# Expert bias moved from a one-hot matmul on the tensor engine to per-expert broadcast loads and a GpSimd add, with new metadata and handshakes in the expert block loop

A Trainium2 kernel in raw Bass, reviewed for correctness before it was run.

## The reference

~~~python
import numpy as np
import jax
import jax.numpy as jnp
def _softmax(x, axis=-1):
    return jax.nn.softmax(x, axis=axis)
def _gelu(x):
    return jax.nn.gelu(x, approximate=True)
def _silu(x):
    return jax.nn.silu(x)
def _sigmoid(x):
    return jax.nn.sigmoid(x)
def _layernorm(x, axis=-1, eps=1e-05):
    m = jnp.mean(x, axis=axis, keepdims=True)
    v = jnp.var(x, axis=axis, keepdims=True)
    return (x - m) / jnp.sqrt(v + eps)
def _scatter_add(tgt, idx, src, axis=0):
    return tgt.at[idx].add(src)
def _segment_sum(src, seg, n):
    return jax.ops.segment_sum(src, seg, n)
kernel_name = 'mk_adaln_ffn_d1_seqx_r4_1ecc4f'
def setup_inputs(seed: int=0):
    np.random.seed(seed)
    _w = jnp.asarray
    def _rec_inputs():
        import jax
        import jax.numpy as jnp
        _rk = jax.random.key(seed)
        x = 7.22e-05 + 1 * jax.random.normal(jax.random.fold_in(_rk, 1), (8, 256, 1024), jnp.float32)
        _lenS = 256 - jax.random.randint(jax.random.fold_in(_rk, 7), (8,), 0, max(1, 256 // 4) + 1, jnp.int32)
        _lenS2 = 256 - jax.random.randint(jax.random.fold_in(_rk, 8), (8,), 0, max(1, 256 // 4) + 1, jnp.int32)
        itok_B_2_6 = jax.random.randint(jax.random.fold_in(_rk, 11), (8,), 2, 7, jnp.int32)
        return (x, itok_B_2_6)
    x, itok_B_2_6 = _rec_inputs()
    def _L0_cond_setup():
        import jax, jax.numpy as jnp
        import numpy as np
        B, N, H, F = (4, 128, 1024, 2752)
        L, R, RANK = (1, 16, 16)
        SCALE = 0.5
        key = jax.random.key(seed)
        ks = jax.random.split(key, 12)
        nrm = lambda k, shape, fan: jax.random.normal(k, shape, jnp.float32) * fan ** (-0.5)
        inp = {'x': jax.random.normal(ks[0], (B, N, H), jnp.float32), 'W_gate': nrm(ks[1], (F, H), H), 'W_up': nrm(ks[2], (F, H), H), 'W_down': nrm(ks[3], (H, F), F), 'A_gate': nrm(ks[4], (L, R, RANK, H), H), 'B_gate': nrm(ks[5], (L, R, F, RANK), RANK), 'A_up': nrm(ks[6], (L, R, RANK, H), H), 'B_up': nrm(ks[7], (L, R, F, RANK), RANK), 'A_down': nrm(ks[8], (L, R, RANK, F), F), 'B_down': nrm(ks[9], (L, R, H, RANK), RANK), 'lora_indices': jax.random.randint(ks[10], (B,), 0, R), 'layer_idx': 0}
        return inp
    _L0_cond_all = _L0_cond_setup()
    _L0_cond_in = {k: v for k, v in _L0_cond_all.items() if k in ('W_gate', 'W_up', 'W_down', 'A_gate', 'B_gate', 'A_up', 'B_up', 'A_down', 'B_down')}
    del _L0_cond_all
    def _L0_ffn_setup():
        import jax, jax.numpy as jnp
        import numpy as np
        TOP_K = 2
        key = jax.random.key(seed)
        k0, k1, k2 = jax.random.split(key, 3)
        B, S, D, H, E = (4, 512, 1024, 1024, 8)
        sc = 1.0 / np.sqrt(D).astype(np.float32)
        x = jax.random.normal(k0, (B, S, D), dtype=jnp.float32)
        W_gate = jax.random.normal(k1, (D, E), dtype=jnp.float32) * sc
        b_gate = jnp.zeros((E,), dtype=jnp.float32)
        W_e = jax.random.normal(k2, (E, D, H), dtype=jnp.float32) * sc
        b_e = jnp.zeros((E, H), dtype=jnp.float32)
        return {'x': x, 'W_gate': W_gate, 'b_gate': b_gate, 'W_e': W_e, 'b_e': b_e}
    _L0_ffn_all = _L0_ffn_setup()
    _L0_ffn_in = {k: v for k, v in _L0_ffn_all.items() if k in ('W_gate', 'b_gate', 'W_e', 'b_e')}
    del _L0_ffn_all
    return {'x': x, 'itok_B_2_6': itok_B_2_6, 'L0_cond_W_gate': _L0_cond_in['W_gate'], 'L0_cond_W_up': _L0_cond_in['W_up'], 'L0_cond_W_down': _L0_cond_in['W_down'], 'L0_cond_A_gate': _L0_cond_in['A_gate'], 'L0_cond_B_gate': _L0_cond_in['B_gate'], 'L0_cond_A_up': _L0_cond_in['A_up'], 'L0_cond_B_up': _L0_cond_in['B_up'], 'L0_cond_A_down': _L0_cond_in['A_down'], 'L0_cond_B_down': _L0_cond_in['B_down'], 'L0_ffn_W_gate': _L0_ffn_in['W_gate'], 'L0_ffn_b_gate': _L0_ffn_in['b_gate'], 'L0_ffn_W_e': _L0_ffn_in['W_e'], 'L0_ffn_b_e': _L0_ffn_in['b_e']}
def reference(x, itok_B_2_6, L0_cond_W_gate, L0_cond_W_up, L0_cond_W_down, L0_cond_A_gate, L0_cond_B_gate, L0_cond_A_up, L0_cond_B_up, L0_cond_A_down, L0_cond_B_down, L0_ffn_W_gate, L0_ffn_b_gate, L0_ffn_W_e, L0_ffn_b_e):
    import jax
    import jax.numpy as jnp
    def _L0_cond_ref(x, W_gate, W_up, W_down, A_gate, B_gate, A_up, B_up, A_down, B_down, lora_indices, layer_idx):
        import jax, jax.numpy as jnp
        import numpy as np
        B, N, H, F = (4, 128, 1024, 2752)
        L, R, RANK = (1, 16, 16)
        SCALE = 0.5
        def lora_add(base, inp, A, B):
            Ab = A[layer_idx][lora_indices]
            Bb = B[layer_idx][lora_indices]
            t = jnp.einsum('bri,bni->bnr', Ab, inp)
            return base + jnp.einsum('bor,bnr->bno', Bb, t) * SCALE
        gate = lora_add(jnp.einsum('bnh,fh->bnf', x, W_gate), x, A_gate, B_gate)
        up = lora_add(jnp.einsum('bnh,fh->bnf', x, W_up), x, A_up, B_up)
        act = jax.nn.silu(gate) * up
        down = lora_add(jnp.einsum('bnf,hf->bnh', act, W_down), act, A_down, B_down)
        return down
    def _L0_ffn_ref(x, W_gate, b_gate, W_e, b_e):
        import jax, jax.numpy as jnp
        import numpy as np
        TOP_K = 2
        logits = x @ W_gate + b_gate
        _, top_idx = jax.lax.top_k(logits, TOP_K)
        y_all = jax.nn.relu(jnp.einsum('bsd,edh->bseh', x, W_e) + b_e)
        y = jnp.take_along_axis(y_all, top_idx[..., None], axis=2)
        return y.mean(axis=2)
    x = x + _L0_ffn_ref(_L0_cond_ref(x, L0_cond_W_gate, L0_cond_W_up, L0_cond_W_down, L0_cond_A_gate, L0_cond_B_gate, L0_cond_A_up, L0_cond_B_up, L0_cond_A_down, L0_cond_B_down, itok_B_2_6, 0), L0_ffn_W_gate, L0_ffn_b_gate, L0_ffn_W_e, L0_ffn_b_e)
    return x
_drawn_inputs = setup_inputs
def setup_inputs(seed=0):
    import zlib
    import numpy as np
    out = dict(_drawn_inputs(seed))
    spreads = {'L0_ffn_b_gate': (0.0, 0.1), 'L0_ffn_b_e': (0.0, 0.1)}
    factors = {}
    for name, (base, spread) in spreads.items():
        noise = np.random.default_rng([zlib.crc32(name.encode()), seed]).standard_normal(out[name].shape)
        drawn = base * np.exp(spread * noise) if base else spread * noise
        out[name] = jnp.asarray(drawn.astype(out[name].dtype))
    for name, factor in factors.items():
        out[name] = (out[name] * factor).astype(out[name].dtype)
    return out
~~~

## The kernel before

This version passed the check below.

Parts that the change does not touch are left out, as marked.

~~~python
from contextlib import ExitStack
import concourse.bass as bass
from concourse import mybir
F32 = mybir.dt.float32
F32R = mybir.dt.float32r
BF16 = mybir.dt.bfloat16
I32 = mybir.dt.int32
U32 = mybir.dt.uint32
ALU = mybir.AluOpType
ACT = mybir.ActivationFunctionType
AX = mybir.AxisListType
T = 2048
H = 1024
F = 2752
NG = 4
NC = 22
NU = 65
S2 = 43
NE = 8
NB = 39
NBP = 40
RW = 3
XAT = [S2 + 4, S2 + 7, S2 + 10, S2 + 13]
EARLY = {(0, 0): S2 + 3, (0, 1): S2 + 5, (0, 2): S2 + 7, (0, 3): S2 + 9, (0, 4): S2 + 15, (0, 5): S2 + 16,
# ... lines 25 to 54 left out
def build(nc, xp, xn, wp, agu, bgu, bdn, itok, wgt, wgb, bg, we, be, cst_f, cst_i, ident_d, ut_d, out):
    pieces = piece_list()
    at = {p: i for i, p in enumerate(pieces)}
    LT = [(12 + t, h, t % 2) for h in range(2) for t in range(4)]
    LT_AT = {(q, h): m for m, (q, h, _) in enumerate(LT)}
    NP = len(pieces)
    ctx = ExitStack()
    with ctx:
        def sb(name, shape, dt):
            return ctx.enter_context(nc.sbuf_tensor(name, shape, dt))
        def sem(name):
            return ctx.enter_context(nc.semaphore(name))
        XO, AO = 0, 8192
        BO = AO + 21 * 1024 + 512
        LO = BO + 2 * 512
        LA = 38 * 32 + 96
        RN = LO + 2 * LA
        R = sb("R", [128, RN], F32R)
        ring = sb("ring", [128, RW * 2048], F32R)
        TT = sb("TT", [96, 3, 512], F32R)
        raw = sb("raw", [128, RW, 1024], F32)
        braw = sb("braw", [96, 2, 512], F32)
        araw = sb("araw", [128, 2, 608], F32)
        ybuf = sb("ybuf", [128, 4, 1024], F32)
        sbuf2 = sb("sbuf2", [128, 4, 512], F32)
        ytp = sb("ytp", [128, 1024], F32)
        ident = sb("ident", [128, 128], F32)
        ut = sb("ut", [128, 256], BF16)
        cf = sb("cf", [128, 352], F32)
        ci = sb("ci", [128, 32], F32)
        wg_s = sb("wg_s", [128, 8, 8], F32)
        bg_s = sb("bg_s", [128, 8], F32)
        Lp = sb("Lp", [128, 2, 4, 8], F32)
        Lg = sb("Lg", [128, 16, 8], F32)
        mx = sb("mx", [128, 16, 8], F32)
        mi = sb("mi", [128, 16, 8], U32)
        lorai = sb("lorai", [128, 8], I32)
        loraf = sb("loraf", [128, 8], F32)
        idx_a = sb("idx_a", [128, 8], U32)
        idx_b = sb("idx_b", [128, 8, NC], U32)
        idx_d = sb("idx_d", [128, 8, 2], U32)
        gidx = sb("gidx", [128, NBP], U32)
        sidx = sb("sidx", [128, NBP], U32)
        meta = sb("meta", [128, 128], I32)
        oE = sb("oE", [128, NBP], F32R)
        msk = sb("msk", [128, 16, 8], BF16)
        oh = sb("oh", [128, 2, 16, 8], BF16)
        posi = sb("posi", [128, 3, 32], U32)
        PS = ctx.enter_context(nc.psum_tensor("PS", [128, 8, 512], F32))
        def x_t(part, k):
            return R[:, XO + part * 4096 + k * 512: XO + part * 4096 + (k + 1) * 512]
        def act_t(c, part):
            o = AO + c * 1024 + part * 512
            return R[:, o:o + 512]
        def b_t(slot):
            return R[0:96, BO + slot * 512: BO + (slot + 1) * 512]
        def a_t(b):
# ... lines 112 to 133 left out
        s_ya, s_yd = sem("s_ya"), sem("s_yd")
        s_yst = sem("s_yst")
        s_lt, s_lc, s_lg, s_L = sem("s_lt"), sem("s_lc"), sem("s_lg"), sem("s_L")
        s_wb = [sem("s_wb0"), sem("s_wb1")]
        s_lm = sem("s_lm")
        s_x0 = sem("s_x0")
        s_v = sem("s_v")
        s_m = sem("s_m")
        s_rk = sem("s_rk")
        s_oe, s_pos, s_ob = sem("s_oe"), sem("s_pos"), sem("s_ob")
        s_f, s_f0, s_f1 = sem("s_f"), sem("s_f0"), sem("s_f1")
        s_oh, s_pm, s_meta = sem("s_oh"), sem("s_pm"), sem("s_meta")
        s_b0, s_bd, s_bias = sem("s_b0"), sem("s_bd"), sem("s_bias")
        s_gd = [sem(f"s_gd{i}") for i in range(3)]
        s_tp, s_tc, s_tlo = sem("s_tp"), sem("s_tc"), sem("s_tlo")
        s_blk, s_zr, s_sc = sem("s_blk"), sem("s_zr"), sem("s_sc")
        y_d = nc.dram_tensor("y_scratch", (T, H), F32).ap()
        tok1 = cf[:, 0:16]
        io8 = cf[:, 16:24]
        io40 = cf[:, 24:64]
        thr = cf[:, 64:80]
        tri = cf[:, 80:208]
        io128 = cf[:, 208:336]
        dump = cf[:, 336:337]
        ecol = cf[:, 337:338]
        cB = ci[:, 0:22]
        cD = ci[:, 22:24]
        block = ctx.enter_context(nc.Block())
        def logit_unit(o):
            return 2 * (o // 3)
        @block.sync
        def _(sp):
            def load(i):
                kind, a, b = pieces[i]
                if i >= RW:
                    sp.wait_ge(s_lo, i - RW + 1)
                if kind == "x":
                    src = xp[a * 4 + b]
                elif kind == "w":
                    src = wp[b]
                else:
                    src = we[a, b]
                sp.dma_start(raw[:, i % RW, :], src).then_inc(s_raw[i % RW], 16)
            def wb_before(n):
                g, s = divmod(n, 16)
                if s < 2:
                    return "w", g, 55 + s
                return "w", g + 1, logit_unit(4 * (s - 2) + 3) + 7
            def load_wb(n):
                if n >= 2:
                    sp.wait_ge(s_lm, 4 * (n - 1))
                sp.dma_start(ytp[:, (n % 2) * 512:(n % 2) * 512 + 512],
                             wgb[n % 16].partition_broadcast(128)).then_inc(s_wb[n % 2], 16)
            sp.dma_start(raw[:, 0, 0:512], wp[0][:, 0:512]).then_inc(s_w0, 16)
            load(1)
            sp.dma_start(raw[:, 0, 512:1024], wp[0][:, 512:1024]).then_inc(s_raw[0], 16)
            sp.dma_start(lorai[:, :], itok.partition_broadcast(128)).then_inc(s_c, 16)
            sp.dma_start(ci[:, :], cst_i).then_inc(s_c, 16)
            load(2)
            for dst, src in ((ident[:, :], ident_d), (ut[:, :], ut_d), (cf[:, :], cst_f), (wg_s[:, :, :], wgt),
                             (bg_s[:, :], bg.partition_broadcast(128))):
                sp.dma_start(dst, src).then_inc(s_cb, 16)
            wb = {}
            for n in range(48):
                wb.setdefault(at[wb_before(n)], []).append(n)
            for i in range(RW, len(pieces)):
                for n in wb.get(i, ()):
                    load_wb(n)
                load(i)
        pool = Jobs()
        def ioa(ap):
            return bass.IndirectOffsetOnAxis(ap=ap, axis=0)
        def gather_a(e, g):
            if g == 0:
                e.wait_ge(s_idx, 3)
            else:
                e.wait_ge(s_ll, 2 * g)
            for b in range(2):
                e.indirect_dma_start(out=araw[:, b, :], out_offset=None, in_=agu,
                                     in_offset=ioa(idx_a[:, 2 * g + b:2 * g + b + 1])).then_inc(s_ar, 16)
        def gather_b(e, g, i):
            n = g * 26 + i
            if n >= 2:
                e.wait_ge(s_bl, n - 1)
            if i < NC:
                for b in range(2):
# ... lines 220 to 241 left out
        for g in range(NG):
            pool.add(g * NU - 30, gather_a, g)
            for i in range(26):
                n = g * 26 + i
                p2 = n - 2
                pool.add(b_use(p2 // 26, p2 % 26) - 6 if n >= 2 else -20, gather_b, g, i)
            pool.add(g * NU + 10, lambda e, g=g: (e.wait_ge(s_pe, g * NU + 6), copy_x(e, g)))
            pool.add(g * NU + NU - 11, store_y, g, 0, 0, 4)
            if g < NG - 1:
# ... lines 251 to 254 left out
        OB = ring[:, 0:1280].rearrange("p (s t b) -> p s t b", s=2, b=NBP)
        OR = ring[:, 1280:1280 + 4096].rearrange("p (q r) -> p q r", r=128)
        def block_hots(e):
            for s in range(2):
                e.wait_ge(s_pos, s + 1)
                e.tensor_tensor(OB[:, s], OB[:, s], tok1.rearrange("p (t b) -> p t b", b=1)
                                .to_broadcast([128, 16, NBP]), ALU.mult).then_inc(s_ob, 1)
        def gather_y(e, b):
            if b == 0:
                e.wait_ge(s_yst, 16 * (2 * NG + 3))
                e.wait_ge(s_pm, 2)
                e.wait_ge(s_x0, 16 * (NG + 1))
                e.wait_ge(s_lt, 8)
            if b >= 3:
                e.wait_ge(s_tp, b - 2)
            e.indirect_dma_start(out=ybuf[:, b % 3, :], out_offset=None, in_=y_d,
                                 in_offset=ioa(gidx[:, b:b + 1])).then_inc(s_gd[b % 3], 16)
        def y_lo(e, b):
            e.wait_ge(s_tc, b + 1)
            e.tensor_tensor(ring_t(b % 2, 1), ytp[:, :], ring_t(b % 2, 0), ALU.subtract).then_inc(s_tlo, 1)
        def scatter(e, b):
            e.wait_ge(s_zr, b + 1)
            if b:
                e.wait_ge(s_sc, 16 * b)
            e.indirect_dma_start(out=out, out_offset=ioa(sidx[:, b:b + 1]),
                                 in_=sbuf2[:, 2 * (b % 2):2 * (b % 2) + 2, :].rearrange("p a n -> p (a n)"),
                                 in_offset=None, compute_op=ALU.add).then_inc(s_sc, 16)
        act = Jobs()
        dve = Jobs()
        def arrived(e, i):
            e.wait_ge(s_raw[i % RW], 16 * (i // RW + 1))
        def piece_dst(i, part):
            kind, a, b = pieces[i]
# ... lines 288 to 296 left out
        def split_hi(e, i):
            kind, a, b = pieces[i]
            if i == 0:
                e.wait_ge(s_w0, 16)
                e.activation(ring_t(0, 0)[:, 0:512], raw[:, 0, 0:512], ACT.Copy).then_inc(s_w0h, 1)
                return
            if i == 1:
                arrived(e, 1)
                e.activation(piece_dst(1, 0), raw[:, 1, :], ACT.Copy).then_inc(s_w0h, 1)
                arrived(e, 0)
                e.activation(ring_t(0, 0)[:, 512:1024], raw[:, 0, 512:1024], ACT.Copy).then_inc(s_hi, 2)
                return
            arrived(e, i)
            if kind == "w":
                n = a * NU + b
                if n >= RW:
                    e.wait_ge(s_pe, n - RW + 1)
            elif kind == "e":
                e.wait_ge(s_pe, early_after(a, b) + 1)
            elif a > 0:
                e.wait_ge(s_pe, (a - 1) * NU + S2)
            e.activation(piece_dst(i, 0), raw[:, i % RW, :], ACT.Copy).then_inc(s_hi, 1)
        def split_lo(e, i):
            if i == 0:
                e.wait_ge(s_w0h, 1)
                e.tensor_tensor(ring_t(0, 1)[:, 0:512], raw[:, 0, 0:512], ring_t(0, 0)[:, 0:512],
                                ALU.subtract).then_inc(s_w0l, 1)
                return
            if i == 1:
                e.wait_ge(s_w0h, 2)
                e.tensor_tensor(piece_dst(1, 1), raw[:, 1, :], piece_dst(1, 0), ALU.subtract).then_inc(s_w0l, 1)
                e.wait_ge(s_hi, 2)
                e.tensor_tensor(ring_t(0, 1)[:, 512:1024], raw[:, 0, 512:1024], ring_t(0, 0)[:, 512:1024],
                                ALU.subtract).then_inc(s_lo, 2)
                return
            e.wait_ge(s_hi, i + 1)
            e.tensor_tensor(piece_dst(i, 1), raw[:, i % RW, :], piece_dst(i, 0), ALU.subtract).then_inc(s_lo, 1)
        for i, (kind, a, b) in enumerate(pieces):
            if kind == "w":
                key = a * NU + b - RW if (a, b) != (0, 0) else -7
            elif kind == "x":
                key = -6 + i * 0.01 if a == 0 else (a - 1) * NU + XAT[b] - RW - 0.1
            elif (a, b) in EARLY:
                key = (NG - 1) * NU + EARLY[a, b] - RW - 0.1
            else:
                break
            act.add(key + 0.5, split_hi, i)
            dve.add(key + 0.55, split_lo, i)
        def grp(ap, off):
            return ap[:, 0:38 * 32].rearrange("p (q m) -> p q m", m=32)[:, :, off:off + 16]
        def a_hi(e, g):
            e.wait_ge(s_ar, 32 * (g + 1))
            e.wait_ge(s_init, 1)
            if g:
                e.wait_ge(s_pe, unit_down(g - 1, 0, 1) + 1)
            for b in range(2):
                e.activation(grp(a_t(b), 0), araw[:, b, :].rearrange("p (q m) -> p q m", m=16),
                             ACT.Copy).then_inc(s_lh, 1)
        def a_lo(e, g):
            for b in range(2):
                e.wait_ge(s_lh, 2 * g + b + 1)
                e.tensor_tensor(grp(a_t(b), 16), araw[:, b, :].rearrange("p (q m) -> p q m", m=16),
                                grp(a_t(b), 0), ALU.subtract).then_inc(s_ll, 1)
        def b_hi(e, n):
            e.wait_ge(s_braw[n % 2], braw_value(n))
            if n >= 2:
                e.wait_ge(s_pe, b_use((n - 2) // 26, (n - 2) % 26) + 1)
            e.activation(b_t(n % 2), braw[:, n % 2, :], ACT.Copy).then_inc(s_bh, 1)
        def b_lo(e, n):
            e.wait_ge(s_bh, n + 1)
            m = b_t(n % 2)[32:64, :]
            e.tensor_tensor(m, braw[32:64, n % 2, :], m, ALU.subtract).then_inc(s_bl, 1)
        def t_hi(e, g):
            e.wait_ge(s_t, 2 * g + 1)
            for q in range(2):
                for r in range(2):
                    e.activation(TT[32 * r:32 * r + 32, q, :], PS[32 * q:32 * q + 32, 2, :], ACT.Copy,
                                 scale=0.5).then_inc(s_th, 1)
        def t_lo(e, g):
            e.wait_ge(s_th, 6 * g + 4)
            for q in range(2):
                e.scalar_tensor_tensor(out=TT[64:96, q, :], in0=PS[32 * q:32 * q + 32, 2, :], scalar=0.5,
                                       in1=TT[0:32, q, :], op0=ALU.mult, op1=ALU.subtract).then_inc(s_tl, 1)
        def td_hi(e, g):
            e.wait_ge(s_t, 2 * g + 2)
            for r in range(2):
                e.activation(TT[32 * r:32 * r + 32, 2, :], PS[0:32, 4, :], ACT.Copy, scale=0.5).then_inc(s_th, 1)
        def td_lo(e, g):
            e.wait_ge(s_th, 6 * g + 6)
            e.scalar_tensor_tensor(out=TT[64:96, 2, :], in0=PS[0:32, 4, :], scalar=0.5, in1=TT[0:32, 2, :],
                                   op0=ALU.mult, op1=ALU.subtract).then_inc(s_tl, 1)
        def silu(e, g, c):
            n = g * NC + c
            e.wait_ge(s_pe, unit_gate(g, c) + 1)
            if n >= 2:
                e.wait_ge(s_a, n - 1)
            bank = 2 * (c % 2)
            if c < NC - 1:
                e.activation(sbuf2[:, c % 2, :], PS[:, bank, :], ACT.Silu).then_inc(s_silu, 1)
            else:
                e.wait_ge(s_act, n)
                e.activation(sbuf2[0:64, c % 2, :], PS[0:64, bank, :], ACT.Silu).then_inc(s_silu, 1)
                e.activation(sbuf2[0:64, 2, :], PS[64:128, bank, :], ACT.Copy).then_inc(s_u21, 1)
        def gated(e, g, c):
            n = g * NC + c
# ... lines 402 to 404 left out
            if c < NC - 1:
                e.wait_ge(s_pe, unit_up(g, c) + 1)
                e.tensor_tensor(sbuf2[:, 2 + c % 2, :], sbuf2[:, c % 2, :], PS[:, 2 * (c % 2) + 1, :],
                                ALU.mult).then_inc(s_a, 1)
            else:
                e.wait_ge(s_u21, g + 1)
                e.tensor_tensor(sbuf2[0:64, 2 + c % 2, :], sbuf2[0:64, c % 2, :], sbuf2[0:64, 2, :],
                                ALU.mult).then_inc(s_a, 1)
        def act_hi(e, g, c):
            n = g * NC + c
            e.wait_ge(s_a, n + 1)
            p = 128 if c < NC - 1 else 64
            e.activation(act_t(c, 0)[0:p, :], sbuf2[0:p, 2 + c % 2, :], ACT.Copy).then_inc(s_ah, 1)
        def act_lo(e, g, c):
            n = g * NC + c
# ... lines 420 to 422 left out
            else:
                dst, p = act_t(c, 0)[64:128, :], 64
            e.tensor_tensor(dst, sbuf2[0:p, 2 + c % 2, :], act_t(c, 0)[0:p, :], ALU.subtract).then_inc(s_act, 1)
        def y_out(e, g, h, tt, s):
            if tt < 3:
                e.wait_ge(s_z, g * 6 + h * 3 + tt + 1)
            else:
                e.wait_ge(s_pe, unit_down(g, h, 10) + 1)
            if g and h == 0:
                e.wait_ge(s_yst, 32 * g)
                e.wait_ge(s_lm, 64 * g)
            dst = ybuf[:, tt, h * 512:(h + 1) * 512]
            if s is s_ya:
                e.activation(dst, PS[:, 4 * h + tt, :], ACT.Copy).then_inc(s, 1)
            else:
                e.tensor_copy(dst, PS[:, 4 * h + tt, :]).then_inc(s, 1)
        def lt_copy(e, m):
            q, h, slot = LT[m]
            e.wait_ge(s_lt, m + 1)
            if m >= 2:
                e.wait_ge(s_lg, m - 1)
            e.activation(ytp[:, slot * 512:(slot + 1) * 512], PS[:, slot, :], ACT.Copy).then_inc(s_lc, 1)
        def best(e, q, t, n):
            e.wait_ge(s_L, n)
# ... lines 447 to 453 left out
        def choice(e, g):
            e.wait_ge(s_L, 4 * (g + 1) if g < NG - 1 else 18)
            ts = slice(4 * g, 4 * g + 4)
            ids = mi[:, ts, 0:2].rearrange("p t (s o) -> p s t o", o=1)
            e.tensor_tensor(oh[:, :, ts, :], io8.rearrange("p (a b e) -> p a b e", a=1, b=1).to_broadcast([128, 2, 4, 8]),
                            ids.to_broadcast([128, 2, 4, 8]), ALU.is_equal).then_inc(s_oe, 1)
            e.wait_ge(s_oe, g + 1)
            e.tensor_tensor(msk[:, ts, :], oh[:, 0, ts, :], oh[:, 1, ts, :], ALU.add).then_inc(s_m, 1)
        def l_step(e, g, o):
# ... lines 463 to 472 left out
            e.tensor_tensor_reduce(out=PS[:, 5 + n % 3, :], in0=ybuf[:, tt, h * 512:(h + 1) * 512],
                                   in1=ytp[:, (s % 2) * 512:(s % 2) * 512 + 512], scale=1.0, scalar=0.0,
                                   op0=ALU.mult, op1=ALU.add, accum_out=Lp[:, h, tt, x:x + 1]).then_inc(s_lm, 1)
        def l_sum(e, g):
            e.wait_ge(s_lm, 64 * (g + 1))
# ... lines 478 to 514 left out
                    (dve if tt % 2 else act).add(unit_down(g, h, 10) + 0.2, y_out, g, h, tt, s_yd if tt % 2 else s_ya)
            if g < NG - 1:
                for o in range(64):
                    dve.add((g + 1) * NU + logit_unit(o) + 0.6, l_step, g, o)
                dve.add((g + 1) * NU + logit_unit(63) + 0.65, l_sum, g)
                dve.add((g + 1) * NU + logit_unit(63) + 0.66, choice, g)
        for q in range(12, 16):
            act.add(unit_down(NG - 1, 1, q - 11) + 0.06, lt_copy, LT_AT[q, 0])
            act.add(unit_down(NG - 1, 1, 10) + 0.2, lt_copy, LT_AT[q, 1])
            if q % 2:
                dve.add(unit_down(NG - 1, 1, 10) + 0.3, l_add, q - 1)
        dve.add(unit_down(NG - 1, 1, 10) + 0.31, choice, NG - 1)
        bias_raw = araw[:, :, :].rearrange("p b n -> p (b n)")[:, 0:1024]
        bias = R[:, 32768:33792]
        def load_bias(e):
            e.wait_ge(s_ll, 2 * NG)
            e.memset(bias_raw, 0.0).then_inc(s_b0, 1)
            e.wait_ge(s_b0, 1)
            e.dma_start(bias_raw[0:8, :], be).then_inc(s_bd, 16)
            e.dma_start(bias_raw[32:40, :], be).then_inc(s_bd, 16)
        def bias_hi(e):
            e.wait_ge(s_bd, 32)
            e.wait_ge(s_pe, NG * NU)
            e.activation(bias, bias_raw, ACT.Copy).then_inc(s_bias, 1)
        def bias_lo(e):
            e.wait_ge(s_bias, 1)
            e.tensor_tensor(bias[32:64, :], bias_raw[32:64, :], bias[32:64, :], ALU.subtract).then_inc(s_bias, 1)
        pool.add(NG * NU - 8, load_bias)
        act.add(NG * NU + 30, bias_hi)
        dve.add(NG * NU + 30, bias_lo)
        def blk_hi(e, b):
            if b == 0:
                e.wait_ge(s_pm, 2)
                e.wait_ge(s_f, 1)
                e.activation(ring_t(0, 0)[:, 0:512], PS[:, 0, :], ACT.Copy).then_inc(s_f0, 1)
                e.wait_ge(s_tp, 1)
                e.activation(ring_t(0, 0)[:, 512:1024], PS[:, 1, :], ACT.Copy).then_inc(s_tc, 1)
                return
            e.wait_ge(s_tp, b + 1)
            if b >= 2:
                e.wait_ge(s_blk, b)
            tp = PS[:, 2 * (b % 2):2 * (b % 2) + 2, :].rearrange("p a n -> p (a n)")
            e.wait_ge(s_tlo, b)
            e.activation(ytp[:, :], tp, ACT.Copy)
            e.activation(ring_t(b % 2, 0), tp, ACT.Copy).then_inc(s_tc, 1)
        def blk_out(e, b):
            e.wait_ge(s_blk, b + 2)
            if b >= 2:
                e.wait_ge(s_sc, 16 * (b - 1))
            z = PS[:, 4 + 2 * (b % 2):6 + 2 * (b % 2), :]
            e.activation(sbuf2[:, 2 * (b % 2):2 * (b % 2) + 2, :], z, ACT.Relu, scale=0.5).then_inc(s_zr, 1)
        def blocks_in_use(e):
            e.wait_ge(s_meta, 1)
            return e.value_load(meta[0:1, 127:128], min_val=32, max_val=NB)
        def when(e, used, b, fn, *args):
            if b < 32:
                fn(*args)
            elif b < NB:
                with e.If(used > b):
                    fn(*args)
        @block.gpsimd
        def _(e):
            e.memset(R[:, LO:RN].bitcast(F32), 0.0).then_inc(s_init, 1)
            pool.run(e)
            block_hots(e)
            used = blocks_in_use(e)
            for b in range(3):
                gather_y(e, b)
            for b in range(NB):
                when(e, used, b + 1, y_lo, e, b + 1)
                when(e, used, b + 3, gather_y, e, b + 3)
                when(e, used, b, scatter, e, b)
            e.wait_ge(s_sc, e.value_load(meta[0:1, 80:81], min_val=16 * 32, max_val=16 * NB))
        @block.scalar
        def _(e):
            act.run(e)
            used = blocks_in_use(e)
            for b in range(NB):
                when(e, used, b, blk_hi, e, b)
                if b:
                    when(e, used, b - 1, blk_out, e, b - 1)
            when(e, used, NB - 1, blk_out, e, NB - 1)
        RT = ytp
        def linker(e, n):
            n = [n]
            def link(ins):
                n[0] += 1
                ins.then_inc(s_v, 1)
                e.wait_ge(s_v, n[0])
            return link
        def adapter_rows(e):
# ... lines 606 to 614 left out
            e.scalar_tensor_tensor(out=idx_d[:, :, :], in0=l3.to_broadcast([128, 8, 2]), scalar=32.0,
                                   in1=cD.rearrange("p (o c) -> p o c", o=1).to_broadcast([128, 8, 2]),
                                   op0=ALU.mult, op1=ALU.add).then_inc(s_idx, 3)
        dve.add(-5.435, adapter_rows)
        @block.vector
        def _(e):
# ... lines 621 to 646 left out
            for q in range(0, 32, 8):
                if q % 16 == 0:
                    e.tensor_tensor(OB[:, q // 16], bc(io40.rearrange("p (o b) -> p o b", o=1), [128, 16, NBP]),
                                    bc(posi[:, 1, q:q + 16].rearrange("p (t o) -> p t o", o=1), [128, 16, NBP]),
                                    ALU.is_equal).then_inc(s_pos, 1)
                e.tensor_tensor(OR[:, q:q + 8, :], bc(io128.rearrange("p (o r) -> p o r", o=1), [128, 8, 128]),
                                bc(posi[:, 2, q:q + 8].rearrange("p (q o) -> p q o", o=1), [128, 8, 128]),
                                ALU.is_equal).then_inc(s_oh, 1)
            eb = RT[:, 672:712]
            cm2 = RT[:, 0:320].rearrange("p (b e) -> p b e", e=8)
            link(e.tensor_tensor(cm2, bc(io40.rearrange("p (b o) -> p b o", o=1), [128, NBP, 8]),
                                 bc(cb.rearrange("p (o e) -> p o e", o=1), [128, NBP, 8]), ALU.is_ge))
            link(e.tensor_reduce(eb, cm2, AX.X, ALU.add))
            link(e.tensor_scalar(eb, eb, 7.0, None, ALU.min))
            link(e.tensor_copy(meta[:, 80:80 + NBP], eb))
            link(e.tensor_scalar(meta[:, 0:NBP], meta[:, 80:80 + NBP], 1, None, ALU.bitwise_and))
            link(e.tensor_scalar(meta[:, NBP:2 * NBP], eb, 8.0, float(NP - 56), ALU.mult, ALU.add))
            link(e.tensor_scalar(meta[:, 80:81], cb[:, 7:8], 16.0, None, ALU.mult))
            link(e.tensor_copy(meta[:, 127:128], cb[:, 7:8]))
            link(e.tensor_scalar(meta[:, 120:127], cb[:, 0:7], 1.0, None, ALU.add))
            e.tensor_tensor(oE[:, :], eb, ecol.to_broadcast([128, NBP]), ALU.is_equal).then_inc(s_meta, 1)
            e.wait_ge(s_rk, 2)
            pm1, isz = RT[:, 712:752], RT[:, 752:792]
            PM = PS[:, 1, 0:NBP]
            e.tensor_scalar(gidx[:, :], PM, -1.0, 0.0, ALU.add, ALU.max).then_inc(s_pm, 1)
            e.tensor_scalar(pm1, PM, -1.0, None, ALU.add)
            link(e.tensor_scalar(isz, PM, 0.0, dump, ALU.is_equal, ALU.mult))
            e.tensor_tensor(sidx[:, :], pm1, isz, ALU.add).then_inc(s_pm, 1)
            e.wait_ge(s_f0, 1)
            e.tensor_tensor(ring_t(0, 1)[:, 0:512], PS[:, 0, :], ring_t(0, 0)[:, 0:512], ALU.subtract).then_inc(s_f1, 1)
            e.wait_ge(s_tc, 1)
            e.tensor_tensor(ring_t(0, 1)[:, 512:1024], PS[:, 1, :], ring_t(0, 0)[:, 512:1024],
                            ALU.subtract).then_inc(s_tlo, 1)
            for ex in range(1, NE):
                if ex >= 2:
                    e.wait_ge(s_blk, e.value_load(meta[0:1, 118 + ex:119 + ex], min_val=1, max_val=NB + 1))
                for k in range(8):
                    if (ex, k) in EARLY:
# ... lines 685 to 687 left out
                    link(e.tensor_copy(s_w_t(ex, k, 0), raw[:, i % RW, :]))
                    e.tensor_tensor(s_w_t(ex, k, 1), raw[:, i % RW, :], s_w_t(ex, k, 0), ALU.subtract).then_inc(s_lo, 1)
        @block.tensor
        def _(e):
            def mm3(out_, hi, lo, whi, wlo, start, stop=False):
                e.matmul(out_, hi, whi, start=start, stop=False)
                e.matmul(out_, hi, wlo, start=False, stop=False)
                return e.matmul(out_, lo, whi, start=False, stop=stop)
            def lora_in(g):
                e.wait_ge(s_ll, 2 * g + 2)
                for b in range(2):
                    for k in range(8):
# ... lines 700 to 704 left out
            def lora_out(g, c, bank, q, last):
                n = g * 26 + c
                e.wait_ge(s_bl, n + 1)
                e.wait_ge(s_tl, 3 * g + 2)
                for b in range(2):
# ... lines 710 to 713 left out
            def first(g, c, q):
                n = g * NU + 2 * c + q
                bank = 2 * (c % 2) + q
                m0 = g * NC + c
                e.wait_ge(*((s_w0l, 1) if n == 0 else (s_lo, at[("w", g, 2 * c + q)] + 1)))
                if m0 >= 2:
                    if q == 0:
# ... lines 721 to 729 left out
                for k in range(8):
# ... lines 731 to 733 left out
                    elif c == 0 and q == 0 and k % 2 == 0:
                        e.wait_ge(s_lo, at[("x", g, k // 2)] + 1)
                    e.matmul(PS[:, bank, :], w[0][:, sl], x_t(0, k), start=(k == 0), stop=False)
                    e.matmul(PS[:, bank, :], w[0][:, sl], x_t(1, k), start=False, stop=False)
                    e.matmul(PS[:, bank, :], w[1][:, sl], x_t(0, k), start=False, stop=False)
                if c == NC - 1:
                    lora_out(g, c, bank, 0, False)
                    lora_out(g, c, bank, 1, True).then_inc(s_pe, 1)
                elif c == 0:
                    if q == 0:
                        lora_in(g)
                    else:
                        lora_out(g, 0, 0, 0, True).then_inc(s_pe, 1)
                        lora_out(g, 0, 1, 1, True).then_inc(s_pe, 1)
                else:
                    lora_out(g, c, bank, q, True).then_inc(s_pe, 1)
            def lora_down_in(g, c):
                e.wait_ge(s_act, g * NC + c + 1)
# ... lines 752 to 761 left out
            def down(g, h, j):
# ... lines 763 to 789 left out
                e.wait_ge(s_tl, 3 * g + 3)
                e.wait_ge(s_bl, g * 26 + NC + 2 * h + 2)
                for tt in range(4):
                    if g == NG - 1 and h == 1:
# ... lines 794 to 800 left out
                    e.matmul(PS[:, 4 * h + tt, :], TT[:, 2, tt * 128:(tt + 1) * 128], b_t(nb_ % 2),
                             start=False, stop=True).then_inc(s_z if tt < 3 else s_pe, 1)
            def logit_turn(m):
                q, h, slot = LT[m]
# ... lines 805 to 807 left out
                if m >= 2:
                    e.wait_ge(s_lc, m - 1)
                e.wait_ge(s_yd if tt % 2 else s_ya, 4 * g + 2 * h + tt // 2 + 1)
                for k in range(4):
                    i = e.transpose(PS[:, slot, k * 128:(k + 1) * 128],
# ... lines 813 to 858 left out
            e.matmul(rk[:, 0:16, :], ut[:, 0:128], msk[:, :, :], start=False, stop=True,
                     skip_group_check=True).then_inc(s_rk, 1)
            keep_warm(50)
            for q in range(32):
# ... lines 863 to 868 left out
            def turn(b):
# ... lines 870 to 872 left out
                for k in range(8):
                    m = e.transpose(PS[:, 2 * (b % 2) + k // 4, (k % 4) * 128:(k % 4 + 1) * 128],
                                    ybuf[:, b % 3, k * 128:(k + 1) * 128], ident[:, :])
                    if b == 0 and k == 0:
                        m.then_inc(s_blk, 1)
                    if b == 0 and k == 3:
                        m.then_inc(s_f, 1)
                m.then_inc(s_tp, 1)
            used = blocks_in_use(e)
            keep_warm(35)
            turn(0)
            keep_warm(8)
            e.wait_ge(s_bias, 2)
            def one(b):
                side = e.value_load(meta[0:1, b:b + 1], min_val=0, max_val=1)
                ready = e.value_load(meta[0:1, NBP + b:NBP + b + 1], min_val=NP - 56, max_val=NP)
                off = e.snap(side * 16384)
                if b == 0:
                    e.wait_ge(s_f1, 1)
                else:
                    e.wait_ge(s_tc, b + 1)
                    e.wait_ge(s_tlo, b + 1)
                e.wait_ge(s_lo, ready)
                if b >= 2:
                    e.wait_ge(s_zr, b - 1)
                def products(ks):
                    for k in ks:
                        kk = slice(k * 128, (k + 1) * 128)
                        hi, lo = ring_t(b % 2, 0)[:, kk], ring_t(b % 2, 1)[:, kk]
                        for n in range(2):
                            o = PS[:, 4 + 2 * (b % 2) + n, :]
                            w = [R[:, bass.ds(off + (k * 2048 + p * 1024 + n * 512), 512)] for p in range(2)]
                            mm3(o, hi, lo, w[0], w[1], start=(k == 0))
                products(range(4))
                if b < 31:
                    turn(b + 1)
                if b == 0:
                    e.wait_ge(s_tlo, 1)
                products(range(4, 8))
                for n in range(2):
                    m = e.matmul(PS[:, 4 + 2 * (b % 2) + n, :], oE[:, b:b + 1].to_broadcast([128, 128]),
                                 bias[:, n * 512:(n + 1) * 512], start=False, stop=True)
                m.then_inc(s_blk, 1)
            for b in range(NB):
                if b >= 31:
                    when(e, used, b + 1, turn, b + 1)
                when(e, used, b, one, b)
def tables():
    import numpy as np
    p = np.arange(128)
    cf = np.zeros((128, 352), np.float32)
    cf[:, 0:16] = 128 * np.arange(16) + p[:, None] + 1
    cf[:, 16:24] = np.arange(8)
    cf[:, 24:64] = np.arange(40)
    cf[:, 64:80] = 128 * np.arange(16)
    e = np.arange(8)
    cf[:, 80:144] = (e[None, :] <= e[:, None]).reshape(-1)
    cf[:, 144:208] = (e[None, :] < e[:, None]).reshape(-1)
    cf[:, 208:336] = np.arange(128)
    cf[:, 336] = 2049 + p
    cf[:, 337] = np.where(p < 8, p, np.where((p >= 32) & (p < 40), p - 32, -1))
    ci = np.zeros((128, 32), np.float32)
    ci[:, 0:22] = ((p % 16) * 22)[:, None] + np.arange(22)
    ci[:, 22:24] = ((p % 16) * 2)[:, None] + np.arange(2)
    ci[:, 24] = p
    ut = np.concatenate([(p[:, None] < p[None, :]), np.ones((128, 128), bool)], 1)
    return cf, ci, np.eye(128, dtype=np.float32), ut
def kernel(**inputs):
    import ml_dtypes
    import numpy as np
    import concourse.bacc as bacc
    from concourse import mybir as mb
    from concourse.bass_utils import run_bass_kernel_spmd as run
    A = {k: np.asarray(v) for k, v in inputs.items()}
# ... lines 947 to 980 left out
    args = [nc.dram_tensor(f"in_{k}", v.shape, mb.dt.from_np(v.dtype), kind="ExternalInput").ap()
            for k, v in arrays.items()]
    out = nc.dram_tensor("out_0", (T + 128, H), mb.dt.float32, kind="ExternalOutput").ap()
# ... lines 984 to 987 left out
~~~

## The change

The change takes the expert bias out of the PE accumulation, so each block no longer needs the `oE` one-hot matmuls or the hi/lo bias split. The sync queue broadcasts each expert's bias row to 128 partitions, in two alternating halves of `AB`, a buffer that reuses the adapter staging space. ScalarE copies the block's PSUM result to `sbuf2`, GpSimd adds the bias half picked by the expert's parity, and ScalarE then applies the halved Relu before the scatter. PSUM banks are released at the copy (`s_zc`) instead of after the Relu.

~~~diff
--- before.py
+++ after.py
@@ -72,10 +72,11 @@
         R = sb("R", [128, RN], F32R)
         ring = sb("ring", [128, RW * 2048], F32R)
         TT = sb("TT", [96, 3, 512], F32R)
         raw = sb("raw", [128, RW, 1024], F32)
-        braw = sb("braw", [96, 2, 512], F32)
-        araw = sb("araw", [128, 2, 608], F32)
+        AB = sb("AB", [128, 2240], F32)
+        braw = AB[0:96, 0:1024].rearrange("p (a n) -> p a n", a=2)
+        araw = AB[:, 1024:2240].rearrange("p (a n) -> p a n", a=2)
         ybuf = sb("ybuf", [128, 4, 1024], F32)
         sbuf2 = sb("sbuf2", [128, 4, 512], F32)
         ytp = sb("ytp", [128, 1024], F32)
         ident = sb("ident", [128, 128], F32)
@@ -95,9 +96,8 @@
         idx_d = sb("idx_d", [128, 8, 2], U32)
         gidx = sb("gidx", [128, NBP], U32)
         sidx = sb("sidx", [128, NBP], U32)
         meta = sb("meta", [128, 128], I32)
-        oE = sb("oE", [128, NBP], F32R)
         msk = sb("msk", [128, 16, 8], BF16)
         oh = sb("oh", [128, 2, 16, 8], BF16)
         posi = sb("posi", [128, 3, 32], U32)
         PS = ctx.enter_context(nc.psum_tensor("PS", [128, 8, 512], F32))
@@ -142,9 +142,9 @@
         s_rk = sem("s_rk")
         s_oe, s_pos, s_ob = sem("s_oe"), sem("s_pos"), sem("s_ob")
         s_f, s_f0, s_f1 = sem("s_f"), sem("s_f0"), sem("s_f1")
         s_oh, s_pm, s_meta = sem("s_oh"), sem("s_pm"), sem("s_meta")
-        s_b0, s_bd, s_bias = sem("s_b0"), sem("s_bd"), sem("s_bias")
+        s_bias, s_zc, s_ba = sem("s_bias"), sem("s_zc"), sem("s_ba")
         s_gd = [sem(f"s_gd{i}") for i in range(3)]
         s_tp, s_tc, s_tlo = sem("s_tp"), sem("s_tc"), sem("s_tlo")
         s_blk, s_zr, s_sc = sem("s_blk"), sem("s_zr"), sem("s_sc")
         y_d = nc.dram_tensor("y_scratch", (T, H), F32).ap()
@@ -154,9 +154,8 @@
         thr = cf[:, 64:80]
         tri = cf[:, 80:208]
         io128 = cf[:, 208:336]
         dump = cf[:, 336:337]
-        ecol = cf[:, 337:338]
         cB = ci[:, 0:22]
         cD = ci[:, 22:24]
         block = ctx.enter_context(nc.Block())
         def logit_unit(o):
@@ -183,8 +182,17 @@
                 if n >= 2:
                     sp.wait_ge(s_lm, 4 * (n - 1))
                 sp.dma_start(ytp[:, (n % 2) * 512:(n % 2) * 512 + 512],
                              wgb[n % 16].partition_broadcast(128)).then_inc(s_wb[n % 2], 16)
+            def load_bias(ex):
+                if ex < 2:
+                    sp.wait_ge(s_ll, 2 * NG)
+                    sp.wait_ge(s_bl, 26 * NG)
+                else:
+                    sp.wait_ge(s_meta, 1)
+                    sp.wait_ge(s_ba, sp.value_load(meta[0:1, 118 + ex:119 + ex], min_val=1, max_val=NB + 1))
+                sp.dma_start(AB[:, (ex % 2) * 1024:(ex % 2) * 1024 + 1024],
+                             be[ex].partition_broadcast(128)).then_inc(s_bias, 16)
             sp.dma_start(raw[:, 0, 0:512], wp[0][:, 0:512]).then_inc(s_w0, 16)
             load(1)
             sp.dma_start(raw[:, 0, 512:1024], wp[0][:, 512:1024]).then_inc(s_raw[0], 16)
             sp.dma_start(lorai[:, :], itok.partition_broadcast(128)).then_inc(s_c, 16)
@@ -198,8 +206,13 @@
                 wb.setdefault(at[wb_before(n)], []).append(n)
             for i in range(RW, len(pieces)):
                 for n in wb.get(i, ()):
                     load_wb(n)
+                if i == at["e", 1, 3]:
+                    load_bias(0)
+                    load_bias(1)
+                if pieces[i][0] == "e" and pieces[i][1] >= 2 and pieces[i][2] == 3:
+                    load_bias(pieces[i][1])
                 load(i)
         pool = Jobs()
         def ioa(ap):
             return bass.IndirectOffsetOnAxis(ap=ap, axis=0)
@@ -271,8 +284,15 @@
                                  in_offset=ioa(gidx[:, b:b + 1])).then_inc(s_gd[b % 3], 16)
         def y_lo(e, b):
             e.wait_ge(s_tc, b + 1)
             e.tensor_tensor(ring_t(b % 2, 1), ytp[:, :], ring_t(b % 2, 0), ALU.subtract).then_inc(s_tlo, 1)
+        def add_bias(e, b):
+            side = e.value_load(meta[0:1, b:b + 1], min_val=0, max_val=1)
+            ready = e.value_load(meta[0:1, 80 + b:81 + b], min_val=16, max_val=16 * NE)
+            e.wait_ge(s_zc, b + 1)
+            e.wait_ge(s_bias, ready)
+            z = sbuf2[:, 2 * (b % 2):2 * (b % 2) + 2, :].rearrange("p a n -> p (a n)")
+            e.tensor_tensor(z, z, AB[:, bass.ds(e.snap(side * 1024), 1024)], ALU.add).then_inc(s_ba, 1)
         def scatter(e, b):
             e.wait_ge(s_zr, b + 1)
             if b:
                 e.wait_ge(s_sc, 16 * b)
@@ -346,8 +366,9 @@
             return ap[:, 0:38 * 32].rearrange("p (q m) -> p q m", m=32)[:, :, off:off + 16]
         def a_hi(e, g):
             e.wait_ge(s_ar, 32 * (g + 1))
             e.wait_ge(s_init, 1)
+            e.wait_ge(s_ba, 1)
             if g:
                 e.wait_ge(s_pe, unit_down(g - 1, 0, 1) + 1)
             for b in range(2):
                 e.activation(grp(a_t(b), 0), araw[:, b, :].rearrange("p (q m) -> p q m", m=16),
@@ -523,26 +544,8 @@
             act.add(unit_down(NG - 1, 1, 10) + 0.2, lt_copy, LT_AT[q, 1])
             if q % 2:
                 dve.add(unit_down(NG - 1, 1, 10) + 0.3, l_add, q - 1)
         dve.add(unit_down(NG - 1, 1, 10) + 0.31, choice, NG - 1)
-        bias_raw = araw[:, :, :].rearrange("p b n -> p (b n)")[:, 0:1024]
-        bias = R[:, 32768:33792]
-        def load_bias(e):
-            e.wait_ge(s_ll, 2 * NG)
-            e.memset(bias_raw, 0.0).then_inc(s_b0, 1)
-            e.wait_ge(s_b0, 1)
-            e.dma_start(bias_raw[0:8, :], be).then_inc(s_bd, 16)
-            e.dma_start(bias_raw[32:40, :], be).then_inc(s_bd, 16)
-        def bias_hi(e):
-            e.wait_ge(s_bd, 32)
-            e.wait_ge(s_pe, NG * NU)
-            e.activation(bias, bias_raw, ACT.Copy).then_inc(s_bias, 1)
-        def bias_lo(e):
-            e.wait_ge(s_bias, 1)
-            e.tensor_tensor(bias[32:64, :], bias_raw[32:64, :], bias[32:64, :], ALU.subtract).then_inc(s_bias, 1)
-        pool.add(NG * NU - 8, load_bias)
-        act.add(NG * NU + 30, bias_hi)
-        dve.add(NG * NU + 30, bias_lo)
         def blk_hi(e, b):
             if b == 0:
                 e.wait_ge(s_pm, 2)
                 e.wait_ge(s_f, 1)
@@ -561,9 +564,12 @@
             e.wait_ge(s_blk, b + 2)
             if b >= 2:
                 e.wait_ge(s_sc, 16 * (b - 1))
             z = PS[:, 4 + 2 * (b % 2):6 + 2 * (b % 2), :]
-            e.activation(sbuf2[:, 2 * (b % 2):2 * (b % 2) + 2, :], z, ACT.Relu, scale=0.5).then_inc(s_zr, 1)
+            y = sbuf2[:, 2 * (b % 2):2 * (b % 2) + 2, :]
+            e.activation(y, z, ACT.Copy).then_inc(s_zc, 1)
+            e.wait_ge(s_ba, b + 2)
+            e.activation(y, y, ACT.Relu, scale=0.5).then_inc(s_zr, 1)
         def blocks_in_use(e):
             e.wait_ge(s_meta, 1)
             return e.value_load(meta[0:1, 127:128], min_val=32, max_val=NB)
         def when(e, used, b, fn, *args):
@@ -573,19 +579,21 @@
                 with e.If(used > b):
                     fn(*args)
         @block.gpsimd
         def _(e):
-            e.memset(R[:, LO:RN].bitcast(F32), 0.0).then_inc(s_init, 1)
+            e.memset(R[:, LO:LO + LA].bitcast(F32), 0.0).then_inc(s_init, 1)
+            e.memset(R[:, LO + LA:RN].bitcast(F32), 0.0).then_inc(s_ba, 1)
             pool.run(e)
             block_hots(e)
             used = blocks_in_use(e)
             for b in range(3):
                 gather_y(e, b)
             for b in range(NB):
                 when(e, used, b + 1, y_lo, e, b + 1)
                 when(e, used, b + 3, gather_y, e, b + 3)
+                when(e, used, b, add_bias, e, b)
                 when(e, used, b, scatter, e, b)
-            e.wait_ge(s_sc, e.value_load(meta[0:1, 80:81], min_val=16 * 32, max_val=16 * NB))
+            e.wait_ge(s_sc, e.value_load(meta[0:1, 126:127], min_val=16 * 32, max_val=16 * NB))
         @block.scalar
         def _(e):
             act.run(e)
             used = blocks_in_use(e)
@@ -659,13 +667,13 @@
             link(e.tensor_reduce(eb, cm2, AX.X, ALU.add))
             link(e.tensor_scalar(eb, eb, 7.0, None, ALU.min))
             link(e.tensor_copy(meta[:, 80:80 + NBP], eb))
             link(e.tensor_scalar(meta[:, 0:NBP], meta[:, 80:80 + NBP], 1, None, ALU.bitwise_and))
+            link(e.tensor_scalar(meta[:, 80:80 + NBP], eb, 16.0, 16.0, ALU.mult, ALU.add))
             link(e.tensor_scalar(meta[:, NBP:2 * NBP], eb, 8.0, float(NP - 56), ALU.mult, ALU.add))
-            link(e.tensor_scalar(meta[:, 80:81], cb[:, 7:8], 16.0, None, ALU.mult))
+            link(e.tensor_scalar(meta[:, 126:127], cb[:, 7:8], 16.0, None, ALU.mult))
             link(e.tensor_copy(meta[:, 127:128], cb[:, 7:8]))
-            link(e.tensor_scalar(meta[:, 120:127], cb[:, 0:7], 1.0, None, ALU.add))
-            e.tensor_tensor(oE[:, :], eb, ecol.to_broadcast([128, NBP]), ALU.is_equal).then_inc(s_meta, 1)
+            e.tensor_scalar(meta[:, 120:126], cb[:, 0:6], 1.0, None, ALU.add).then_inc(s_meta, 1)
             e.wait_ge(s_rk, 2)
             pm1, isz = RT[:, 712:752], RT[:, 752:792]
             PM = PS[:, 1, 0:NBP]
             e.tensor_scalar(gidx[:, :], PM, -1.0, 0.0, ALU.add, ALU.max).then_inc(s_pm, 1)
@@ -881,9 +889,8 @@
             used = blocks_in_use(e)
             keep_warm(35)
             turn(0)
             keep_warm(8)
-            e.wait_ge(s_bias, 2)
             def one(b):
                 side = e.value_load(meta[0:1, b:b + 1], min_val=0, max_val=1)
                 ready = e.value_load(meta[0:1, NBP + b:NBP + b + 1], min_val=NP - 56, max_val=NP)
                 off = e.snap(side * 16384)
@@ -893,27 +900,24 @@
                     e.wait_ge(s_tc, b + 1)
                     e.wait_ge(s_tlo, b + 1)
                 e.wait_ge(s_lo, ready)
                 if b >= 2:
-                    e.wait_ge(s_zr, b - 1)
+                    e.wait_ge(s_zc, b - 1)
                 def products(ks):
                     for k in ks:
                         kk = slice(k * 128, (k + 1) * 128)
                         hi, lo = ring_t(b % 2, 0)[:, kk], ring_t(b % 2, 1)[:, kk]
                         for n in range(2):
                             o = PS[:, 4 + 2 * (b % 2) + n, :]
                             w = [R[:, bass.ds(off + (k * 2048 + p * 1024 + n * 512), 512)] for p in range(2)]
-                            mm3(o, hi, lo, w[0], w[1], start=(k == 0))
+                            m = mm3(o, hi, lo, w[0], w[1], start=(k == 0), stop=(k == 7))
+                    return m
                 products(range(4))
                 if b < 31:
                     turn(b + 1)
                 if b == 0:
                     e.wait_ge(s_tlo, 1)
-                products(range(4, 8))
-                for n in range(2):
-                    m = e.matmul(PS[:, 4 + 2 * (b % 2) + n, :], oE[:, b:b + 1].to_broadcast([128, 128]),
-                                 bias[:, n * 512:(n + 1) * 512], start=False, stop=True)
-                m.then_inc(s_blk, 1)
+                products(range(4, 8)).then_inc(s_blk, 1)
             for b in range(NB):
                 if b >= 31:
                     when(e, used, b + 1, turn, b + 1)
                 when(e, used, b, one, b)
@@ -929,9 +933,8 @@
     cf[:, 80:144] = (e[None, :] <= e[:, None]).reshape(-1)
     cf[:, 144:208] = (e[None, :] < e[:, None]).reshape(-1)
     cf[:, 208:336] = np.arange(128)
     cf[:, 336] = 2049 + p
-    cf[:, 337] = np.where(p < 8, p, np.where((p >= 32) & (p < 40), p - 32, -1))
     ci = np.zeros((128, 32), np.float32)
     ci[:, 0:22] = ((p % 16) * 22)[:, None] + np.arange(22)
     ci[:, 22:24] = ((p % 16) * 2)[:, None] + np.arange(2)
     ci[:, 24] = p
~~~

## The check

The check is the build for the chip, then a run in the instruction-level simulator with its race detector on. The run must end, and the outputs must be finite and agree with the reference within bounds. The ways it can end:

A. it passes
B. a data race: two accesses to the same memory (SBUF, PSUM or DRAM) that nothing orders, a PSUM bank conflict among them
C. a semaphore race: a wait that different increments can meet, or an increment or clear that is not ordered with a wait and can change what the wait sees
D. deadlock or hang: instructions wait on each other for ever, whether the build finds the cycle, the simulator stops, or the run times out
E. NaN or inf turns up in an output or on the way
F. wrong values: finite, but they differ from the reference by more than the check allows
G. a read of memory that was never written or still holds another tile's data, or an access out of bounds
H. the build refuses the kernel: no space, an operand or instruction that the hardware rules do not allow, or a check of the builder such as low-precision accumulation
I. the chip stops the program with an error

## The review, before the run

**Block handshake.** Per block the chain is PE `s_blk`, then the ACT copy (`s_zc`), the GpSimd add (`s_ba`), the ACT Relu (`s_zr`) and the scatter (`s_sc`).
- The second memset gives `s_ba` = 1, so `add_bias(b)` brings it to b+2. `blk_out` waits `s_ba, b + 2`. Counts match.
- PE block b reuses its banks after `s_zc, b - 1`, which is the copy of block b-2. Safe.
- `sbuf2` is rewritten after `s_sc, 16 * (b - 1)`, so scatter b-2 has landed. Safe.

**Deadlock.** In GpSimd trip b, `y_lo(b+1)` needs `blk_hi(b+1)`. ACT issues that before `blk_out(b)`, and `add_bias(b)` follows. `blk_hi(b+2)` needs `s_tlo` b+2, which is given before `add_bias(b)`. No cycle.

On SP, `load_bias(ex)` waits for the adds of experts up to ex-2. Their weights come before (ex,3) in the piece list. No cycle.

The first two loads wait `s_bl` = 104, which needs the PE only as far as the last group's first down half. Piece (1,3) overwrites activation chunks 14 and 15, so it should sit later than that. The list itself is not shown.

**Reuse of `AB`.** `s_bl` ≥ 104 means every `b_lo`, and through `s_bh` every `b_hi`, has read `braw`. `s_ll` ≥ 8 does the same for `araw`. Later overwrites wait `s_ba` ≥ `cb[ex-2] + 1`, which is exactly the last add of expert ex-2. No WAR hazard.

**Metadata.** Columns 0:40 hold the side, 40:80 the weight threshold, 80:120 16·expert+16 (16 to 128), 120:126 `cb+1` for ex 2 to 7, 126 the scatter total and 127 the block count. No overlap, and the value bounds fit. Each write is linked, and the last raises `s_meta`.

**Removed PE wait on `s_bias`.** Block 0 still waits `s_f1`. DVE raises it after all its jobs and after ACT's `s_f0`, so the old readers of banks 4 and 5 are finished.

**Adapter zeroing.** `a_hi` waits on both `s_init` and `s_ba`. Safe.

**Numerics, space and operands.** The bias is now added in fp32, and Relu with scale 0.5 keeps the formula. `AB` takes the columns of `braw` plus `araw`. GpSimd touches only SBUF. The dynamic slice ends at 2048 of 2240.

**Least trusted: `s_bias`.** All eight bias DMAs end in `.then_inc(s_bias, 16)`. SP issues `load_bias(0)` and `load_bias(1)` back to back with nothing between. `add_bias` then waits `e.wait_ge(s_bias, ready)` with ready = 16 for expert 0 and 32 for expert 1.

The Trainium skill, "DMA: Bandwidth & Descriptors", says a DMA's 16 increments come from engines that finish independently. It also says a queue's DMAs do not complete in order, and asks for one semaphore per in-flight slot. So 16 can be, for instance, 10 from load 0 and 6 from load 1, or all of load 1. The wait for 16 does not prove that half 0 has arrived.

The problem repeats. `load_bias(2)` is issued once expert 0's adds are done, and no instruction need yet have seen load 1 complete. The wait for 32 can then be met by loads 0 and 2. Load 3 may likewise overlap load 2.

The loads are issued long before the first add, so simulated values would probably be right. Ordering comes only from elapsed time, and an ordering checker should object.

The visible older code avoids this shape. `s_raw` is per slot, `s_wb` and `s_braw` are pairs, `s_gd` is three semaphores, the first half-load has its own `s_w0`, and scatters wait for one another. Two semaphores indexed by `ex % 2`, with thresholds 16·(ex//2+1), would close it: load ex+2 starts only after expert ex's adds, and if expert ex has no blocks its load may still need a wait of its own.

The way out is a checker that treats one SP queue's DMAs as FIFO.

Chances: A 25%, B 7%, C 58%, D 4%, E 1%, F 1%, G 1%, H 3%, I 0%.

Forecast: C

## The result

The version failed with a semaphore race.

~~~text
SemaphoreRace: Pool (I-26797) waits for semaphore $152 s_bias >= 16, which can be met by SP (I-727) (incremented it to 16) and also by SP (I-730) (incremented it to 32): on hardware the wait may pass after either.
~~~

## The repair

A later version passed the same check. Against the failing version:

~~~diff
--- before.py
+++ after.py
@@ -184,38 +184,39 @@
                 sp.dma_start(ytp[:, (n % 2) * 512:(n % 2) * 512 + 512],
                              wgb[n % 16].partition_broadcast(128)).then_inc(s_wb[n % 2], 16)
             def load_bias(ex):
                 if ex < 2:
                     sp.wait_ge(s_ll, 2 * NG)
                     sp.wait_ge(s_bl, 26 * NG)
                 else:
                     sp.wait_ge(s_meta, 1)
                     sp.wait_ge(s_ba, sp.value_load(meta[0:1, 118 + ex:119 + ex], min_val=1, max_val=NB + 1))
+                if ex:
+                    sp.wait_ge(s_bias, 16 * ex)
                 sp.dma_start(AB[:, (ex % 2) * 1024:(ex % 2) * 1024 + 1024],
                              be[ex].partition_broadcast(128)).then_inc(s_bias, 16)
             sp.dma_start(raw[:, 0, 0:512], wp[0][:, 0:512]).then_inc(s_w0, 16)
             load(1)
             sp.dma_start(raw[:, 0, 512:1024], wp[0][:, 512:1024]).then_inc(s_raw[0], 16)
             sp.dma_start(lorai[:, :], itok.partition_broadcast(128)).then_inc(s_c, 16)
             sp.dma_start(ci[:, :], cst_i).then_inc(s_c, 16)
             load(2)
             for dst, src in ((ident[:, :], ident_d), (ut[:, :], ut_d), (cf[:, :], cst_f), (wg_s[:, :, :], wgt),
                              (bg_s[:, :], bg.partition_broadcast(128))):
                 sp.dma_start(dst, src).then_inc(s_cb, 16)
             wb = {}
             for n in range(48):
                 wb.setdefault(at[wb_before(n)], []).append(n)
             for i in range(RW, len(pieces)):
                 for n in wb.get(i, ()):
                     load_wb(n)
-                if i == at["e", 1, 3]:
-                    load_bias(0)
-                    load_bias(1)
+                if i in (at["e", 1, 0], at["e", 1, 2]):
+                    load_bias(pieces[i][2] // 2)
                 if pieces[i][0] == "e" and pieces[i][1] >= 2 and pieces[i][2] == 3:
                     load_bias(pieces[i][1])
                 load(i)
         pool = Jobs()
         def ioa(ap):
             return bass.IndirectOffsetOnAxis(ap=ap, axis=0)
         def gather_a(e, g):
             if g == 0:
                 e.wait_ge(s_idx, 3)
~~~

## Which parts matter

Each of these was run through the same check:

- only the part of the repair at lines 193 to 193 (from `sp.dma_start(AB[:, (ex % 2) * 1024:(ex % 2) * 1024 + 1024],`) of the failing version: passed the check
- only the part of the repair at lines 210 to 212 (from `if i == at["e", 1, 3]:`) of the failing version: passed the check

## Why

**The fault.** All bias loads end in `.then_inc(s_bias, 16)` on one semaphore. In the failing version SP reaches piece (1,3) and runs `load_bias(0)` and `load_bias(1)` one after the other.

For `ex < 2` each call is two waits and a DMA: `s_ll`, `s_bl`, then `dma_start`. The second call's waits are already met by the first call, and neither concerns `s_bias`. So load 1 is issued with load 0 possibly still in flight. The tool's I-727 and I-730 are three apart, which fits these two DMAs with load 1's two waits between them.

On GpSimd, `add_bias` waits `e.wait_ge(s_bias, ready)`. Here `ready` is 16·expert + 16, so a wait for 16 belongs to a block of expert 0. The simulator saw load 0 bring the semaphore to 16 and load 1 bring it to 32. Nothing keeps load 1's increments from arriving before load 0's are complete. The wait can therefore pass on a mixture, and 16 does not identify half 0 of `AB` as filled. That is the message.

**The repair, first part.** `sp.wait_ge(s_bias, 16 * ex)` before every load after the first keeps load ex from being issued until all earlier bias loads are complete. The semaphore then cannot pass 16·ex without load ex. Each threshold 16·(ex+1) has one meaning, for all eight loads. Run alone, this part passed. It cures the fault.

**The repair, second part.** `load_bias(0)` moves to piece (1,0) and `load_bias(1)` to piece (1,2). Run alone, this also passed, with no wait on `s_bias` in SP. The likely reason lies in `load(i)`, which waits `sp.wait_ge(s_lo, i - RW + 1)`, so pieces up to i-3 have been loaded and split. If a piece issued after load 0 is among those seen before load 1, load 0 may count as ordered first through that piece.

That needs `at["e", 1, 2]` to be at least four above `at["e", 1, 0]`, so other pieces must stand between them. The test `if (ex, k) in EARLY:` inside `for ex in range(1, NE):` suggests that some pieces of expert 1 are interleaved with others, but the rest of `EARLY` and `piece_list` are left out. If they were adjacent, this explanation would not hold.

The same mechanism would explain why the later loads were accepted. With pieces in list order, about eight pieces pass from `load_bias(1)` to `load_bias(2)` and between each later pair, and the load just before `load_bias(2)` has waited for piece (1,7), which was issued after bias load 1.

**What is needed.** Either part is enough for the check. The explicit wait states the order in the code itself and does not depend on the piece list. With it in place, the move is not needed for the check. By the code, it gives load 0 time to finish before SP waits for it, but no timing was shown.

The evidence does not settle by which rule the checker accepted the second part alone.

## On a chip

By the Trainium skill, "DMA: Bandwidth & Descriptors", the engines of a DMA finish independently, and two DMAs in flight on one semaphore can fill each other's count. Fast engines could thus supply two increments each while slow ones still owe load 0, and `add_bias` could add stale bytes on some partitions. The loads are probably issued well before the first add, so the window looks narrow, but the piece list is left out and no chip run was shown.

## The review in hindsight

The forecast was right. The step that decided it was noticing that SP issues `load_bias(0)` and `load_bias(1)` "back to back with nothing between" on one semaphore, while the consumer waits for 16 and 32. The tool names exactly that pair.

Two statements went too far. "The problem repeats" claimed the same exposure for loads 1 and 2 and for loads 2 and 3. The run of only the move leaves those without any wait on `s_bias`, and it passed. The review did not follow `sp.wait_ge(s_lo, i - RW + 1)` in `load`: with the pieces in list order, SP waits between those bias loads for pieces that were issued after the earlier one.

Also, 16 being "all of load 1" does not fit the same skill page. A semaphore write lands only after earlier writes of its engine, so if both loads use all 16 engines of one queue, complete increments of load 1 imply load 0's data. A mixture such as 10 and 6 is the real danger.

The two semaphores proposed as a remedy were not run.

## What to carry to other kernels

When several DMAs count on one semaphore with growing thresholds, check for each pair of neighbours what makes the issuer see the first complete before it issues the second. If nothing does, a threshold that counts only the first does not say which transfer landed. Waiting for the earlier total before the next issue was enough for the check here. Before calling a later pair unordered, follow the issuer's other waits as well: here later pairs were accepted without a wait on the shared semaphore. That acceptance is not proof for a chip.
